# A change to a kernel

A Trainium2 kernel in raw Bass. Each change is traced through the code before it is run; then its result is given, and at the end why.

## The inputs

From the reference program:

~~~python
kernel_name = 'mk_perceiver_d2_seqx_r4_c86b9d'
~~~

The reference program's inputs, by name, type and shape:

~~~text
x: float32 [32, 64, 256]
ctx_768: float32 [32, 256, 192]
mask_BxS2_bk0: bool [32, 256]
L0_xattn_W_q: float32 [256, 512]
L0_xattn_W_k: float32 [192, 512]
L0_xattn_W_v: float32 [192, 512]
L0_xattn_W_o: float32 [512, 256]
L0_xattn_b_o: float32 [256]
L0_attn_wq: float32 [256, 256]
L0_attn_wk_a: float32 [64, 256]
L0_attn_wk_b: float32 [256, 64]
L0_attn_wv_a: float32 [64, 256]
L0_attn_wv_b: float32 [256, 64]
L0_attn_wo: float32 [256, 256]
L0_ffn_weight: float32 [256, 256]
L0_ffn_ln_gamma: float32 [256]
L0_ffn_ln_beta: float32 [256]
L1_xattn_Wq: float32 [256, 256]
L1_xattn_bq: float32 [256]
L1_xattn_Wk: float32 [256, 192]
L1_xattn_bk: float32 [256]
L1_xattn_Wv: float32 [256, 192]
L1_xattn_bv: float32 [256]
L1_xattn_Wo: float32 [256, 256]
L1_xattn_bo: float32 [256]
L1_attn_ln_scale: float32 [256]
L1_attn_ln_bias: float32 [256]
L1_attn_W_hidden: float32 [256, 1024]
L1_attn_b_hidden: float32 [1024]
L1_attn_W_qk: float32 [256, 128]
L1_attn_b_qk: float32 [128]
L1_attn_os_weight: float32 [2, 128]
L1_attn_os_bias: float32 [2, 128]
L1_attn_W_out: float32 [512, 256]
L1_attn_b_out: float32 [256]
L1_ffn_router_w: float32 [160, 256]
L1_ffn_expert_bias: float32 [160]
L1_ffn_w_gate: float32 [160, 128, 256]
L1_ffn_w_down: float32 [160, 256, 128]
L1_ffn_w_gate_shared: float32 [128, 256]
L1_ffn_w_down_shared: float32 [256, 128]
~~~

## The kernel

This version passes the check below. Parts that the changes do not touch are left out, as marked.

~~~python
from contextlib import ExitStack
from math import sqrt
import numpy as np
import concourse.bass as bass
from concourse import mybir
F32 = mybir.dt.float32
I32 = mybir.dt.int32
U32 = mybir.dt.uint32
U8 = mybir.dt.uint8
ALU = mybir.AluOpType
ACT = mybir.ActivationFunctionType
AX = mybir.AxisListType
P = 128
BATCHES, SEQ, DIM = 32, 64, 256
CTX, CDIM = 256, 192
TILES = BATCHES * SEQ // P
H0, D0 = 8, 64
H1, D1 = 16, 16
TOKENS = BATCHES * SEQ
EXPERTS, TOPK, INTER = 160, 8, 128
BLOCKS = -(-((TOKENS * TOPK + EXPERTS * (P - 1)) // P) // 4) * 4
ROWS = BLOCKS * P
PAIRS = TOKENS * TOPK
PAGES = (PAIRS + EXPERTS * (P - 1)) // P
EARLY = 8
PAGE_BITS = 16
WIDE = 272
NEG = -3.4028234663852886e38
class Chain:
    def __init__(self, nc, ctx, eng, name):
        self.eng, self.sem, self.n = eng, ctx.enter_context(nc.semaphore(name)), 0
    def link(self, ins):
        self.n += 1
        ins.then_inc(self.sem, 1)
        self.eng.wait_ge(self.sem, self.n)
    def reset(self):
        if self.n:
            self.eng.sem_clear(self.sem)
        self.n = 0
def constants():
    ident = np.eye(P, dtype=np.float32)
# ... lines 42 to 53 left out
def bc(ap, axis, n):
    shape = list(ap.shape)
    shape[axis] = n
    return ap.broadcast_to(shape)
def phase2_weights(a, sb):
    loads = []
    def const(dst, src):
        loads.append((dst, src))
    def weights(name, rows, cols, p=P):
        w = sb(name, [p, rows // p, cols])
        const(w[:, :, :], a[name].rearrange("(c p) n -> p c n", p=p))
        return w
    def spread(name, n):
        w = sb(name, [P, n])
        const(w[:, :], bc(a[name].rearrange("(a n) -> a n", a=1), 0, P))
        return w
    def column(name, n):
        w = sb(name, [P, n])
        const(w[:, :], a[name])
        return w
    wf = weights("wf", DIM, DIM)
    wqd, wod = weights("wqd", DIM, DIM), weights("wod", DIM, DIM)
# ... lines 76 to 85 left out
    wr, be = weights("wr", DIM, EXPERTS), spread("be", EXPERTS)
# ... lines 87 to 93 left out
    tern = sb("tern", [P, 2, DIM])
    return (tern, wf, wqd, wod, wka, wkb, wva, wvb, bqd, bkd, bvd, bod, lns, lnb, wh, bh, bg, wqk, bqk, osw, osb, wout, bout,
            wgs, wds, wr, be, tri, ones, base, pairs, half), loads
class Turns:
    def __init__(self, nc, sem, name, plan):
        self.name, self.plan = name, plan
        self.sem = {e: sem(f"{name}_{e}") for e in ("pe", "dve", "act", "pool")}
        self.per, self.at = plan.get(name, ({e: 0 for e in self.sem}, {}))
        self.n, self.seen = {}, {}
    def done(self, i, e, ins, event):
        n = self.n.setdefault(i, {k: 0 for k in self.sem})
        n[e] += 1
        assert self.at.get(event, (e, n[e])) == (e, n[e]) and not any(v[e] for k, v in self.n.items() if k > i), (self.name, event, i)
        self.seen[event] = (e, n[e])
        self.plan[self.name] = (n, self.seen)
        ins.then_inc(self.sem[e], 1)
    def wait(self, eng, events, i):
        if i >= 0:
            e, k = max(self.at.get(event, ("pe", 1)) for event in ([events] if isinstance(events, str) else events))
            eng.wait_ge(self.sem[e], i * self.per[e] + k)
def weave(parts):
    due = []
    for start, part in parts:
        due.append([start + next(part), len(due), start, part])
    while due:
        due.sort()
        first = due[0]
        at = next(first[3], None)
        if at is None:
            due.remove(first)
        else:
            first[0] = max(first[0], first[2] + at)
def later_keys(nc, a, G, D, bank, cT, kT, vv, weights, s_ctx):
    pe, act, sp = nc.tensor, nc.scalar, nc.sync
    wka, wkb, wva, wvb, bkd = weights
    def keys_values(i, banks_free=None):
        z = i % 2
        yield -6.24
        G.wait(sp, "v3", i - 2)
        sp.dma_start(cT[z][:, :, :], a["ctx2"][i]).then_inc(s_ctx[z], 16)
        yield 8.64
        pe.wait_ge(s_ctx[z], (i // 2 + 1) * 16)
        if i == 0:
            banks_free()
        for m in range(2):
            D.wait(pe, f"e{4 + m}", i - 1)
            pe.matmul(bank[m][:, :], wka[:, 0, m * P:(m + 1) * P], cT[z][:, 0, :], start=True, stop=False)
        yield 13.06
        for m in range(2):
            r = slice(64 * m, 64 * m + 64)
            G.done(i, "pe", pe.matmul(bank[m][:, :], wkb[r, 0, m * P:(m + 1) * P], cT[z][r, 1, :], start=False, stop=True), f"k{m}")
        for m in range(2):
            yield (1.78, 15.72)[m]
            G.wait(act, f"k{m}", i)
            D.wait(act, "s1", i - 2)
            G.done(i, "act", act.activation(kT[z][:, m, :], bank[m][:, :], ACT.Identity, bias=bkd[:, m:m + 1]), f"k{m}e")
        yield -239.21
        for m in range(2):
            D.wait(pe, f"e{6 + m}", i - 1)
        for t in range(2):
            yield (-151.75, 20.80)[t]
            cols = slice(t * DIM, (t + 1) * DIM)
            for m in range(2):
                q = 2 * m + t
                pe.matmul(bank[2 + m][:, cols], cT[z][:, 0, q * P:(q + 1) * P], wva[:, 0, :], start=True, stop=False)
            for m in range(2):
                q, r = 2 * m + t, slice(64 * m, 64 * m + 64)
                G.done(i, "pe", pe.matmul(bank[2 + m][:, cols], cT[z][r, 1, q * P:(q + 1) * P], wvb[r, 0, :], start=False, stop=True), f"v{q}")
        for m in range(2):
            yield (21.90, -289.55)[m]
            G.wait(act, f"v{2 * m + 1}", i)
            D.wait(act, "pv", i - 2)
            G.done(i, "act", act.copy(vv[z][:, 2 * m:2 * m + 2, :], bank[2 + m][:, :].rearrange("p (c n) -> p c n", c=2)), f"v{m}e")
    return keys_values
def phase2(nc, a, turns, keys_values, routes, rings, sem, bank, X, XN, ident, small, dchain, pool_waits, resident, kT, vv, qs, qb, bg2, sc):
    tops, rates, spots, todo_row, xs_d, xf_d = routes
    ex, pT, xw, slot_id, w, xgT, h, s_rows, s_todo, s_w = rings
    pe, dve, act, pool, sp = nc.tensor, nc.vector, nc.scalar, nc.gpsimd, nc.sync
    ph = ExitStack()
    with ph:
        def sb(name, shape, dt=F32):
            return ph.enter_context(nc.sbuf_tensor(name, shape, dt))
        def pair(name, shape, dt=F32):
            return [sb(f"{name}{z}", shape, dt) for z in range(2)]
        (tern, wf, wqd, wod, wka, wkb, wva, wvb, bqd, bkd, bvd, bod, lns, lnb, wh, bh, bg, wqk, bqk, osw, osb, wout, bout,
         wgs, wds, wr, be, tri, ones, base, pairs, half) = resident
        s_set, s_max = sem("s_set2"), sem("s_max")
        xq = sb("xq", [P, DIM])
        xqT = sb("xqT", [P, 2, P])
        x3 = sb("x3", [P, DIM])
        stC = sb("stC", [P, 16])
        xnC = sb("xnC", [P, DIM])
        xbC = pair("xbC", [P, DIM])
        xT = sb("xTC", [P, 2, P])
        qx = sb("qxC", [P, 2, 2, 2, 64])
        nm = sb("nmC", [P, 8, 2])
        sums = sb("sumsC", [P, 8, 2])
        rec = sb("recC", [P, 8, 2])
        recx = sb("recx", [P, 2, 2, P])
        recT = sb("recT", [P, 512])
        both = sb("bothC", [P, 512])
        oT = sb("oTC", [P, 2, P])
        x4 = sb("x4", [P, DIM])
        stE = sb("stE", [P, 16])
        xbE = sb("xbE", [P, DIM])
        xnE = sb("xnE", [P, 2, DIM])
        xTE = sb("xTE", [P, 2, P])
        qk = sb("qk", [P, 4, P])
        qk2 = sb("qk2", [P, P])
        th, hid = sb("th", [P, 512]), sb("hid", [P, 512])
        gu, gt = sb("gu", [P, 4, P]), sb("gt", [P, 4, P])
        rel = sb("rel", [P, P])
        att = sb("att", [P, P])
        og = sb("og", [P, 512])
        xfT = sb("xfT", [P, 2, P])
        lg = sb("lg", [P, EXPERTS])
        ez = sb("ez", [P, EXPERTS])
        sel = sb("sel", [P, EXPERTS])
        top = sb("top", [P, 8])
        ones_e = sb("ones_e", [P, EXPERTS])
        before = pair("before", [P, EXPERTS])
        need = sb("need", [P, EXPERTS])
        grown = sb("grown", [P, 2, EXPERTS])
        ends = pair("ends", [P, EXPERTS])
        room, lift, origin = sb("room", [P, EXPERTS]), sb("lift", [P, EXPERTS]), base
        fresh = sb("fresh", [P, 2, EXPERTS])
        late = sb("late", [P, EXPERTS])
        spot = sb("spot", [P, 2, EXPERTS])
        whole = sb("whole", [P, TOPK], U32)
        s_common = [sem(f"s_common{z}") for z in range(3)]
# ... lines 224 to 229 left out
        for z in range(2):
            pool.memset(xw[z][:, :, DIM:WIDE], 0.0).then_inc(s_set, 1)
        last_row = pool.to_reg(ROWS - 1)
        pe.transpose(bank[6][0:1, 0:P], sc[:, 7:8], ident[:, :]).then_inc(s_max, 1)
        dve.memset(ones_e[:, :], 1.0).then_inc(s_set, 1)
        dve.tensor_scalar(lift[:, :], origin[:, :], -1.0, float(P), ALU.mult, ALU.add).then_inc(s_set, 1)
        dve.wait_ge(s_max, 1)
        dve.tensor_reduce(sc[0:1, 3:4], bank[6][0:1, 0:P], AX.X, ALU.max).then_inc(s_max, 1)
        pe.wait_ge(s_max, 2)
        pe.matmul(bank[7][:, 0:1], ones[0:1, 0, :], sc[0:1, 3:4], start=True, stop=True).then_inc(s_max, 1)
        dve.wait_ge(s_max, 3)
        link(dve.tensor_copy(sc[:, 2:3], bank[7][:, 0:1]))
        link(dve.reciprocal(sc[:, 3:4], sc[:, 2:3]))
        dve.tensor_scalar(sc[:, 5:6], sc[:, 2:3], float(np.float32(128.0 - 1e-5)) / 128, None, ALU.mult)
        link(dve.tensor_scalar(sc[:, 3:4], sc[:, 3:4], 128.0, None, ALU.mult))
        dve.tensor_scalar(sc[:, 4:5], sc[:, 2:3], sc[:, 1:2], 1.0 / 128, ALU.mult, ALU.mult)
        link(dve.tensor_scalar(sc[:, 6:7], sc[:, 5:6], -1.0, None, ALU.mult))
        dve.tensor_tensor(sc[:, 4:5], sc[:, 4:5], sc[:, 3:4], ALU.mult).then_inc(s_set, 1)
        for e in (pe, dve, pool):
            e.wait_ge(s_set, 9)
        dchain.reset()
        C, D, E, F, R, G = turns
        V, W, Y = (Count(nc, sem, n) for n in ("common_turn", "common_up", "common_down"))
        def halves(b):
            return b[:, 0:2 * P].rearrange("p (c n) -> p c n", c=2)
        def mean_var(S, i, st, x, name, scale=1.0, shift=1e-5):
            link(dve.bn_stats(st[:, 0:6], x))
            link(dve.bn_aggr(st[:, 6:8], st[:, 0:6]))
            S.done(i, "dve", dve.tensor_scalar(st[:, 8:9], st[:, 7:8], scale, shift, ALU.mult, ALU.add), name)
        def power(st):
            return pool.tensor_tensor(st[:, 9:10], st[:, 8:9], small[:, 0:1], ALU.pow)
        def stage_c(i):
            z = i % 2
            yield -11.77
            C.wait(dve, "xqT", i - 1)
            C.done(i, "dve", dve.tensor_scalar(xq[:, :], XN[:, i, :], sc[:, 5:6], sc[:, 6:7], ALU.min, ALU.max), "xq")
            yield -7.02
            C.wait(pe, "xq", i)
            E.wait(pe, "x5", i - 2)
            for c in range(2):
                last = pe.transpose(bank[6][:, c * P:(c + 1) * P], xq[:, c * P:(c + 1) * P], ident[:, :])
            C.done(i, "pe", last, "xqT")
            yield -14.21
            C.wait(act, "xqT", i)
            C.wait(act, "yc", i - 1)
            C.done(i, "act", act.copy(xqT[:, :, :], halves(bank[6])), "xqTe")
            yield 2.95
            C.wait(pe, "xqTe", i)
            for c in range(2):
                last = pe.matmul(bank[6][:, DIM:512], xqT[:, c, :], tern[:, c, :], start=(c == 0), stop=(c == 1))
            C.done(i, "pe", last, "yc")
            yield 7.97
            C.wait(dve, "yc", i)
            C.wait(dve, "xb", i - 1)
            C.done(i, "dve", dve.scalar_tensor_tensor(out=x3[:, :], in0=bank[6][:, DIM:512], scalar=sc[:, 4:5], in1=X[:, i, :],
                                                      op0=ALU.mult, op1=ALU.add), "x3")
            C.wait(dve, "x3", i)
            mean_var(C, i, stC, x3[:, :], "var")
            yield -106.23
            C.wait(pool, "var", i)
            C.done(i, "pool", power(stC), "rstd")
            yield 13.91
            C.wait(dve, "rstd", i)
            C.wait(dve, "xnT", i - 1)
            C.done(i, "dve", dve.tensor_scalar(xnC[:, :], x3[:, :], stC[:, 6:7], stC[:, 9:10], ALU.subtract, ALU.mult), "xn")
            yield -485.69
            E.wait(pool, "x4", i - 2)
            C.wait(pool, "x3", i)
            C.done(i, "pool", pool.tensor_tensor(xbC[z][:, :], x3[:, :], bod[:, :], ALU.add), "xb")
            yield -201.22
            C.wait(pe, "xn", i)
            for c in range(2):
                last = pe.transpose(bank[6][:, c * P:(c + 1) * P], xnC[:, c * P:(c + 1) * P], ident[:, :])
            C.done(i, "pe", last, "xnT")
            yield -104.85
            C.wait(act, "xnT", i)
            C.wait(act, "q", i - 1)
            C.done(i, "act", act.copy(xT[:, :, :], halves(bank[6])), "xT")
            yield -194.16
            C.wait(pe, "xT", i)
            C.wait(pe, "x3", i)
            for m in range(2):
                for c in range(2):
                    last = pe.matmul(bank[6][:, DIM + m * P:DIM + (m + 1) * P], wqd[:, c, m * P:(m + 1) * P], xT[:, c, :],
                                     start=(c == 0), stop=(c == 1))
            C.done(i, "pe", last, "q")
            yield -65.07
            C.wait(act, "q", i)
            D.wait(act, "s1", i - 1)
            for m in range(2):
                src = bank[6][:, DIM + m * P:DIM + (m + 1) * P].rearrange("p (b t) -> p b t", b=2)
                for h in range(2):
                    last = act.activation(qx[:, m, :, h, :], src, ACT.Identity, bias=qb[:, m, h:h + 1], scale=qs[:, h:h + 1])
            C.done(i, "act", last, "qx")
        def scores(i, m):
            z = i % 2
            yield (-2.04, 9.92)[m]
            if m == 0:
                C.wait(pe, "qx", i)
                for name in ("k0e", "k1e", "v0e", "v1e"):
                    G.wait(pe, name, i)
            for b in range(2):
                for hp in range(4):
                    if m and b == 0:
                        D.wait(pe, f"e{hp}", i)
                    rows = slice(32 * hp, 32 * hp + 32)
                    last = pe.matmul(bank[hp][:, 256 * b:256 * b + 256], qx[rows, m, b, :, :].rearrange("p h t -> p (h t)"),
                                     kT[z][rows, m, 256 * b:256 * b + 256], start=True, stop=True)
            D.done(i, "pe", last, f"s{m}")
        def softmax(i, u):
            m, hp, bk = u // 4, u % 4, bank[4 + u % 2]
            yield (1.93, 0.26, 3.70, 5.03, 17.30, 12.36, 24.61, 21.58)[u]
            D.wait(dve, f"s{m}", i)
            D.wait(dve, f"e{u}", i - 1)
            D.done(i, "dve", dve.tensor_reduce(nm[:, u, :], bank[hp][:, :].rearrange("p (b n) -> p b n", b=2), AX.X, ALU.max, negate=True), f"m{u}")
            yield (-96.72, -91.11, -451.19, -70.38, -215.18, -21.59, -177.25, 31.36)[u]
            D.wait(act, f"m{u}", i)
            D.wait(act, f"pT{u}", i - 1)
            D.wait(act, "rec", i - 1)
            for b in range(2):
                last = act.activation(ex[:, u, 256 * b:256 * b + 256], bank[hp][:, 256 * b:256 * b + 256], ACT.Exp,
                                      bias=nm[:, u, b:b + 1], accum_out=sums[:, u, b:b + 1])
            D.done(i, "act", last, f"e{u}")
            yield (8.89, 8.19, 19.27, 16.46, 25.99, 24.06, 27.88, -143.46)[u]
            D.wait(pe, f"e{u}", i)
            if u >= 2:
                D.wait(pe, f"pT{u - 2}e", i)
            elif u == 0:
                D.wait(pe, "norm", i - 1)
            else:
                E.wait(pe, "x4", i - 1)
            for q in range(4):
                last = pe.transpose(bk[:, q * P:(q + 1) * P], ex[:, u, q * P:(q + 1) * P], ident[:, :])
            D.done(i, "pe", last, f"pT{u}")
            yield (-195.07, -564.70, -298.24, -153.99, -98.39, -216.78, -214.27, 21.92)[u]
            eng, en, copy = (act, "act", act.copy) if u % 2 or u == 0 else (dve, "dve", dve.tensor_copy)
            D.wait(eng, f"pT{u}", i)
            D.wait(eng, "pv", i - 1)
            D.done(i, en, copy(pT[:, u, :], bk[:, :]), f"pT{u}e")
        def mix(i):
            z = i % 2
            yield 29.16
            D.wait(dve, [f"e{u}" for u in range(8)], i)
            D.wait(dve, "recx", i - 1)
            D.done(i, "dve", dve.reciprocal(rec[:, :, :], sums[:, :, :]), "rec")
            yield 32.18
            D.wait(pool, "rec", i)
            D.wait(pool, "recT", i - 1)
            for m in range(2):
                for b in range(2):
                    src = bc(rec[:, 4 * m:4 * m + 4, b:b + 1], 2, 2 * D1)
                    last = pool.tensor_tensor(recx[:, m, b, :].rearrange("p (u n) -> p u n", u=4), src,
                                              bc(half[:, :].rearrange("p (o n) -> p o n", o=1), 1, 4), ALU.mult)
            D.done(i, "pool", last, "recx")
            yield -9.85
            D.wait(pe, "pT6e", i)
            D.wait(pe, "pT7e", i)
            for m in range(2):
                for b in range(2):
                    at = (2 * m + b) * P
                    for kc in range(2):
                        q = 2 * b + kc
                        for hp in range(4):
                            u = 4 * m + hp
                            last = pe.matmul(bank[4][32 * hp:32 * hp + 32, at:at + P], vv[z][:, q, 32 * u:32 * u + 32],
                                             pT[:, u, q * P:(q + 1) * P], start=(kc == 0), stop=(kc == 1))
            D.done(i, "pe", last, "pv")
            yield -20.55
            D.wait(pe, "recx", i)
            D.wait(pe, "pT7e", i)
            for m in range(2):
                for b in range(2):
                    last = pe.transpose(bank[5][:, (2 * m + b) * P:(2 * m + b + 1) * P], recx[:, m, b, :], ident[:, :])
            D.done(i, "pe", last, "recT")
            yield 19.44
            D.wait(act, "recT", i)
            D.wait(act, "norm", i - 1)
            D.done(i, "act", act.copy(recT[:, :], bank[5][:, :]), "recTe")
            yield 32.97
            D.wait(dve, "pv", i)
            D.wait(dve, "recTe", i)
            D.done(i, "dve", dve.tensor_tensor(both[:, :], bank[4][:, :], recT[:, :], ALU.mult), "norm")
            D.wait(dve, "norm", i)
            D.wait(dve, "yp", i - 1)
            parts = both[:, :].rearrange("p (m b h t) -> p m b h t", m=2, b=2, h=2)
            for m in range(2):
                last = dve.tensor_tensor(oT[:, m, :].rearrange("p (b t) -> p b t", b=2), parts[:, m, :, 0, :], parts[:, m, :, 1, :], ALU.add)
            D.done(i, "dve", last, "ot")
            yield -418.80
            D.wait(pe, "ot", i)
            D.wait(pe, "recTe", i)
            for c in range(2):
                last = pe.matmul(bank[5][:, 0:DIM], oT[:, c, :], wod[:, c, :], start=(c == 0), stop=(c == 1))
            D.done(i, "pe", last, "yp")
        def stage_e(j):
# ... lines 425 to 435 left out
            E.done(j, "pool", power(stE), "rstda")
            yield -401.92
            E.wait(dve, "xnT", j - 1)
            E.done(j, "dve", dve.scalar_tensor_tensor(out=xnE[:, 0, :], in0=x4[:, :], scalar=stE[:, 6:7], in1=lns[:, :],
                                                      op0=ALU.subtract, op1=ALU.mult), "xc")
            yield -22.48
            E.wait(dve, "xc", j)
            E.wait(dve, "rstda", j)
            E.done(j, "dve", dve.scalar_tensor_tensor(out=xnE[:, 1, :], in0=xnE[:, 0, :], scalar=stE[:, 9:10], in1=lnb[:, :],
                                                      op0=ALU.mult, op1=ALU.add), "xn")
            yield -226.65
            E.wait(pool, "x5", j - 1)
            E.done(j, "pool", pool.tensor_tensor(xbE[:, :], x4[:, :], bout[:, :], ALU.add), "xbE")
            yield -97.34
            E.wait(pe, "xn", j)
            C.wait(pe, "qx", j + 1 if j + 1 < TILES else j)
            E.wait(pe, "x5", j - 1)
            for c in range(2):
                last = pe.transpose(bank[6][:, c * P:(c + 1) * P], xnE[:, 1, c * P:(c + 1) * P], ident[:, :])
            E.done(j, "pe", last, "xnT")
            yield -4.50
            E.wait(act, "xnT", j)
            E.wait(act, "g", j - 1)
            E.done(j, "act", act.copy(xTE[:, :, :], halves(bank[6])), "xT")
            yield -207.82
            E.wait(pe, "xT", j)
            R.wait(pe, "spot", j - 1)
            for c in range(2):
                last = pe.matmul(bank[7][:, 0:P], wqk[:, c, :], xTE[:, c, :], start=(c == 0), stop=(c == 1))
            E.done(j, "pe", last, "qk")
            yield 2.15
            for c in range(2):
                last = pe.matmul(bank[6][:, :], xTE[:, c, :], wh[:, c, 0:512], start=(c == 0), stop=(c == 1))
            E.done(j, "pe", last, "h")
            yield 20.78
            E.wait(act, "qk", j)
            E.wait(act, "qk2", j - 1)
            act.activation(qk[:, 1, :], bank[7][:, 0:P], ACT.Identity, bias=bqk[:, 0:1], scale=0.5)
            E.done(j, "act", act.activation(qk[:, 0, :], bank[7][:, 0:P], ACT.Tanh, bias=bqk[:, 0:1], scale=0.5), "qke")
            yield -91.85
            E.wait(dve, "qke", j)
            E.wait(dve, "sim", j - 1)
# ... lines 478 to 494 left out
            E.wait(act, "hid", j - 1)
            E.done(j, "act", act.activation(th[:, :], hid[:, :], ACT.Tanh, scale=0.5), "th")
            yield 21.63
            E.wait(dve, "th", j)
# ... lines 499 to 527 left out
            yield -7.54
            E.wait(dve, "gt", j)
            E.done(j, "dve", dve.scalar_tensor_tensor(out=gu[:, :, :].rearrange("p c n -> p (c n)"), in0=gt[:, :, :].rearrange("p c n -> p (c n)"), scalar=1.0,
                                                      in1=gu[:, :, :].rearrange("p c n -> p (c n)"), op0=ALU.add, op1=ALU.mult), "gate")
# ... lines 532 to 542 left out
            E.wait(dve, "xbE", j)
            E.done(j, "dve", dve.tensor_tensor(X[:, j, :], bank[6][:, 0:DIM], xbE[:, :], ALU.add), "x5")
            E.wait(dve, "x5", j)
            mean_var(E, j, stE, X[:, j, :], "varf")
            yield 37.99
# ... lines 548 to 550 left out
            E.wait(dve, "rstdf", j)
            F.wait(dve, "xfT", j - 2)
            if j >= 2:
                dve.wait_ge(s_rows[z], j // 2 * 16 * TOPK)
                dve.wait_ge(s_xf[z], j // 2 * 16)
            E.done(j, "dve", dve.tensor_scalar(xw[z][:, 0, 0:DIM], X[:, j, :], stE[:, 6:7], stE[:, 9:10], ALU.subtract, ALU.mult), "xf")
            E.wait(sp, "xf", j)
            sp.dma_start(xf_d.rearrange("(t p) n -> t p n", p=P)[j], xw[z][:, 0, 0:DIM]).then_inc(s_xf[z], 16)
            yield -285.91
            E.wait(pool, "xf", j)
            pool.tensor_copy(xw[z][:, 1:TOPK, 0:DIM], bc(xw[z][:, 0:1, 0:DIM], 1, TOPK - 1))
            E.done(j, "pool", pool.tensor_copy(xw[z][:, :, DIM:DIM + 1].bitcast(U32).rearrange("p k o -> p (k o)"),
                                               pairs[:, j * TOPK:(j + 1) * TOPK]), "xw")
        def grow(j):
            R.wait(pool, "spot", j)
            R.wait(pool, "ids", j - 1)
            pool.tensor_scalar(grown[:, 0, :], need[:, :], float(P), None, ALU.mult)
            step(pool.tensor_tensor(grown[:, 1, :], need[:, :], fresh[:, 1, :], ALU.mult))
            pool.tensor_tensor(room[:, :], room[:, :], grown[:, 0, :], ALU.add)
            pool.tensor_tensor(lift[:, :], lift[:, :], grown[:, 0, :], ALU.add)
            R.done(j, "pool", pool.tensor_tensor(origin[:, :], origin[:, :], grown[:, 1, :], ALU.add), "grown")
        def stage_f(j):
            z = j % 2
            yield 25.59
            E.wait(pe, "xf", j)
            E.wait(pe, "gt", j)
            for c in range(2):
                last = pe.transpose(bank[7][:, c * P:(c + 1) * P], xw[z][:, 0, c * P:(c + 1) * P], ident[:, :])
            F.done(j, "pe", last, "xfT")
            yield -144.34
            F.wait(act, "xfT", j)
            F.wait(act, "lg", j - 1)
            F.done(j, "act", act.copy(xfT[:, :, :], halves(bank[7])), "xfTe")
            yield 29.60
            F.wait(pe, "xfTe", j)
            for c in range(2):
                last = pe.matmul(bank[7][:, DIM:DIM + EXPERTS], xfT[:, c, :], wr[:, c, :], start=(c == 0), stop=(c == 1))
            F.done(j, "pe", last, "lg")
            yield -486.13
            F.wait(dve, "lg", j)
            F.wait(dve, "ez", j - 1)
            F.done(j, "dve", dve.tensor_tensor(lg[:, :], bank[7][:, DIM:DIM + EXPERTS], be[:, :], ALU.add), "lge")
            yield 14.02
            F.wait(act, "lge", j)
            F.wait(act, "sel", j - 1)
            F.done(j, "act", act.activation(ez[:, :], lg[:, :], ACT.Exp, scale=-1.0), "ez")
            yield -355.05
            F.wait(dve, "ez", j)
            link(dve.tensor_scalar(rates[:, j, :], ez[:, :], -1.0, -1.0, ALU.mult, ALU.add))
            link(dve.max(top[:, :], rates[:, j, :]))
            link(dve.match_replace(out=ez[:, :], in_to_replace=top[:, :], in_values=rates[:, j, :], imm_value=1.0))
            R.wait(dve, "rank", j - 1)
            R.wait(dve, "before", j - 1)
            F.done(j, "dve", dve.tensor_scalar(sel[:, :], ez[:, :], 0.0, None, ALU.is_gt), "sel")
            yield -379.03
            F.wait(pool, "sel", j)
            R.wait(pool, "rank", j - 1)
            R.done(j, "pool", pool.tensor_tensor(before[z][:, :], before[1 - z][:, :], sel[:, :], ALU.add), "before")
            yield 34.54
            F.wait(pe, "sel", j)
            F.wait(pe, "lge", j)
            R.wait(pe, "before", j - 1)
            rank, after = bank[7][:, 0:EXPERTS], bank[7][:, 256:256 + EXPERTS]
            pe.matmul(rank, tri[:, 0, :], sel[:, :], start=True, stop=False)
            pe.matmul(rank, ones[:, 0, :], before[1 - z][:, :], start=False, stop=True)
            yield -146.38
            R.wait(pe, "before", j)
            R.done(j, "pe", pe.matmul(after, ones[:, 0, :], before[z][:, :], start=True, stop=True), "rank")
            yield -39.08
            R.wait(dve, "rank", j)
            R.wait(dve, "grown", j - 1)
            link(dve.tensor_tensor(need[:, :], after, room[:, :], ALU.is_gt))
            link(dve.tensor_tensor_scan(ends[z][:, :], ones_e[:, :], need[:, :], ends[1 - z][:, EXPERTS - 1:EXPERTS], ALU.mult, ALU.add))
            link(dve.scalar_tensor_tensor(out=fresh[:, 0, :], in0=ends[z][:, :], scalar=float(P), in1=lift[:, :], op0=ALU.mult, op1=ALU.subtract))
            dve.tensor_tensor(late[:, :], rank, room[:, :], ALU.is_ge)
            link(dve.tensor_tensor(fresh[:, 1, :], fresh[:, 0, :], origin[:, :], ALU.subtract))
            dve.tensor_tensor(spot[:, 0, :], rank, origin[:, :], ALU.add)
            R.done(j, "dve", dve.tensor_tensor(spot[:, 1, :], late[:, :], fresh[:, 1, :], ALU.mult), "spot")
            yield 38.42
            R.wait(dve, "spot", j)
            link(dve.tensor_tensor(spot[:, 0, :], spot[:, 0, :], spot[:, 1, :], ALU.add))
            link(dve.tensor_tensor(spots[:, j, :], spot[:, 0, :], sel[:, :], ALU.mult))
            link(dve.max(tops[:, j, :], spots[:, j, :]))
            link(dve.tensor_scalar(whole[:, :], tops[:, j, :], 1.0, None, ALU.subtract))
            if j >= 2:
                dve.wait_ge(s_rows[z], j // 2 * 16 * TOPK)
            dve.tensor_scalar(slot_id[z][:, :], whole[:, :], (1 << PAGE_BITS) - 1, None, ALU.bitwise_and)
            E.wait(dve, "xw", j)
            R.done(j, "dve", dve.tensor_scalar(xw[z][:, :, DIM + 1:DIM + 2].bitcast(U32).rearrange("p k o -> p (k o)"), whole[:, :], PAGE_BITS, None,
                                               ALU.logical_shift_right), "ids")
            yield 20.80
            if j < TILES - 1:
                grow(j)
            for k in range(TOPK):
                yield (47.60, -147.38, -265.62, -402.66, -929.45, -425.55, -194.73, -197.20)[k]
                R.wait(pool, "ids", j)
                pool.indirect_dma_start(out=xs_d, out_offset=bass.IndirectOffsetOnAxis(ap=slot_id[z][:, k:k + 1], axis=0),
                                        in_=xw[z][:, k, :], in_offset=None, bounds_check=last_row, oob_is_err=False).then_inc(s_rows[z], 16)
            if j == TILES - 1:
                grow(j)
        def first_weights():
            yield -20.90
            sp.wait_ge(s_rows[0], 16 * TOPK)
            with nc.allow_non_contiguous_dma(reason="one word of each page"):
                sp.dma_start(todo_row[0:1, 0:EARLY], page_words(xs_d)[0:1, 0:EARLY, :].rearrange("p q o -> p (q o)")).then_inc(s_todo, 16)
            sp.wait_ge(s_todo, 16)
            D.wait(sp, "pv", TILES - 1)
            for r in range(EARLY):
                load_weights(sp, a, todo_row, r, w[r], s_w[r])
        def common_in():
            for n in range(TILES // 2):
                yield 1.60 * n
                if n == 0:
                    D.wait(sp, [f"pT{u}" for u in range(8)], TILES - 1)
                V.wait(sp, "pe", n - 3)
                for z in range(2):
                    sp.wait_ge(s_xf[z], (n + 1) * 16)
                sp.dma_start(ex[:, 5 + n % 3, :].rearrange("p (g n) -> p g n", g=2), xf_d.rearrange("(q g p) n -> q p g n", g=2, p=P)[n]).then_inc(s_common[n % 3], 16)
        def common_turn():
            for n in range(TILES // 2):
# ... lines 671 to 675 left out
                for z in range(2):
                    for c in range(2):
                        last = pe.transpose(bank[n % 2][:, c * DIM + z * P:c * DIM + (z + 1) * P], ex[:, 5 + n % 3, z * DIM + c * P:z * DIM + (c + 1) * P], ident[:, :])
                V.done("pe", last)
                V.wait(act, "pe", n)
                W.wait(act, "pe", n - 2)
                V.done("act", act.copy(ex[:, n % 2, :], bank[n % 2][:, :]))
        def common_up():
            for n in range(TILES // 2):
                yield 2.20 * n
                V.wait(pe, "act", n)
                W.wait(pe, "act", n - 2)
                for c in range(2):
                    last = pe.matmul(bank[2 + n % 2][:, 0:DIM], wgs[:, c, :], ex[:, n % 2, c * DIM:(c + 1) * DIM], start=(c == 0), stop=(c == 1))
                W.done("pe", last)
                W.wait(act, "pe", n)
                Y.wait(act, "pe", n - 2)
                W.done("act", act.activation(ex[:, 4, n % 2 * DIM:n % 2 * DIM + DIM], bank[2 + n % 2][:, 0:DIM], ACT.Silu))
        def common_down():
            for n in range(TILES // 2):
                yield 2.20 * n
                if n == 0:
                    D.wait(pe, "norm", TILES - 1)
                    E.wait(pe, ("x4", "x5"), TILES - 1)
                W.wait(pe, "act", n)
                Y.wait(pe, "dve", n - 3)
                for z in range(2):
                    at = n % 2 * DIM + z * P
                    last = pe.matmul(bank[4 + n % 3][:, z * DIM:(z + 1) * DIM], ex[:, 4, at:at + P], wds[:, 0, :], start=True, stop=True)
                Y.done("pe", last)
        def common_out():
            for n in range(TILES // 2):
                yield 2.20 * n
                Y.wait(dve, "pe", n)
                Y.done("dve", dve.tensor_tensor(X[:, 2 * n:2 * n + 2, :], bank[4 + n % 3][:, :].rearrange("p (g n) -> p g n", g=2), X[:, 2 * n:2 * n + 2, :], ALU.add))
        period = 42.90
        parts = [(695.07, first_weights()), (724.22, common_in()), (736.69, common_turn()), (741.84, common_up()), (745.96, common_down()), (752.11, common_out())]
        for i in range(TILES):
            parts += [(i * period + 24.00, scores(i, m)) for m in range(2)] + [(i * period + 24.00, softmax(i, u)) for u in range(8)]
            if i:
                parts.append((i * period, keys_values(i)))
            parts += [(i * period, stage_c(i)), (i * period + 24.00, mix(i)), (i * period + 46.00, stage_e(i)), (i * period + 64.00, stage_f(i))]
        weave(parts)
        dchain.reset()
        pool_waits.reset()
    nc.all_engine_barrier()
class Count:
    def __init__(self, nc, sem, name):
        self.sem = {e: sem(f"{name}_{e}") for e in ("pe", "dve", "act")}
    def done(self, e, ins):
        ins.then_inc(self.sem[e], 1)
    def wait(self, eng, e, b):
        if b >= 0:
            eng.wait_ge(self.sem[e], b + 1)
def page_words(xs_d):
    return xs_d.rearrange("(q p) w -> p q w", p=P)[:, :, DIM + 1:DIM + 2]
def load_weights(sp, a, todo_row, q, dst, s_w):
    e = sp.value_load(todo_row[0:1, q:q + 1].bitcast(U32))
    sp.dma_start(dst, a["wexp"][bass.ds(e, 1)].rearrange("a p n -> (a p) n"), bounds_check="skip_entire_dma").then_inc(s_w, 16)
def experts(nc, a, sem, bank, ident, todo_row, xs_d, y_d, X, tops, rates, spots, wts, spare, rings, dchain, out):
    pe, dve, act, pool, sp = nc.tensor, nc.vector, nc.scalar, nc.gpsimd, nc.sync
    DEEP = 8
    UP, DOWN, AHEAD, STRIDE, WEIGHED = 2, 4, 6, 87, 12
    DOUBLES = 16
    ex, pT, xw, slot_id, w, xgT, h, s_rows, s_todo, s_w = rings
    ph = ExitStack()
    with ph:
        xg = ph.enter_context(nc.sbuf_tensor("xg", [P, DOUBLES, 2, WIDE], F32))
        y = ph.enter_context(nc.sbuf_tensor("y", [P, DEEP, DIM], F32))
        zw = ph.enter_context(nc.sbuf_tensor("zw", [P, TILES, TOPK], F32))
        total = ph.enter_context(nc.sbuf_tensor("total", [P, 4, TILES], F32))
        junk = ph.enter_context(nc.sbuf_tensor("junk", [P, 2, EXPERTS], F32))
# ... lines 748 to 753 left out
        T, U, D = (Count(nc, sem, n) for n in ("turn", "up", "down"))
# ... lines 755 to 759 left out
        def load(b):
            z = b % DEEP
            D.wait(sp, "pe", b - DEEP)
            load_weights(sp, a, todo_row, 2 * steps[b // 2] + b % 2, w[z], s_w[z])
        def load_rows(d):
            gone = d - DOUBLES
            if gone >= 0:
                T.wait(act, "pe", 2 * gone + 1)
                b = 2 * gone + 1
                act.wait_ge(s_y[b % DEEP], (b // DEEP + 1) * 16)
            act.dma_start(xg[:, d % DOUBLES, :, :], doubles[steps[d]]).then_inc(s_g[d % DOUBLES], 16)
        def turn(b):
            z, bk = b % DEEP, bank[b % 4]
            d = b // 2
            pe.wait_ge(s_g[d % DOUBLES], (d // DOUBLES + 1) * 16)
            T.wait(pe, "dve", b - 4)
            for c in range(2):
                last = pe.transpose(bk[:, c * P:(c + 1) * P], xg[:, d % DOUBLES, b % 2, c * P:(c + 1) * P], ident[:, :])
            T.done("pe", last)
            T.wait(dve, "pe", b)
            U.wait(dve, "pe", b - DEEP)
            T.done("dve", dve.tensor_copy(xgT[z][:, :, :], bk[:, 0:2 * P].rearrange("p (c n) -> p c n", c=2)))
        def up(b):
            z, bk = b % DEEP, bank[4 + b % 2]
            pe.wait_ge(s_w[z], (b // DEEP + 1) * 16)
            T.wait(pe, "dve", b)
            U.wait(pe, "act", b - 2)
            for c in range(2):
                last = pe.matmul(bk[:, 0:P], w[z][:, c * P:(c + 1) * P], xgT[z][:, c, :], start=(c == 0), stop=(c == 1))
            U.done("pe", last)
            U.wait(act, "pe", b)
            D.wait(act, "pe", b - DEEP)
            U.done("act", act.activation(h[z][:, :], bk[:, 0:P], ACT.Silu))
# ... lines 793 to 824 left out
        def spread(n):
            if n == 0:
                act.wait_ge(s_wts, 1)
            t, k = diags[n // TOPK], n % TOPK
            act.activation(diag[n], ident[:, :], ACT.Copy, scale=wts[:, t, k:k + 1]).then_inc(s_diag, 1)
        for z in range(2):
            sp.wait_ge(s_rows[z], 16 * TOPK * TILES // 2)
# ... lines 832 to 853 left out
        RING = len(g)
# ... lines 855 to 900 left out
        for t in range(TILES):
            n = place[t]
            if sums[t] == "p":
                act.wait_ge(s_mix, n + 1)
                act.copy(X[:, t, :], bank[n % 4][:, 0:DIM]).then_inc(s_copy, 1)
                act.wait_ge(s_copy, n + 1)
                act.dma_start(outs[t], X[:, t, :]).then_inc(s_out, 16)
# ... lines 908 to 913 left out
def phase1_weights(a, sb):
    groups = {"k": [], "q": [], "m": [], "v": [], "o": []}
    def load(group, name, shape, dst, src):
        buf = sb(name, shape)
        groups[group].append((dst(buf), src))
        return buf
# ... lines 920 to 942 left out
def phase1(nc, a, plan, keys_values, sem, bank, X, XN, ident, head, small, dchain, resident, loads, prepared, sc, amaxes, xs_d):
    pe, dve, act, pool, sp = nc.tensor, nc.vector, nc.scalar, nc.gpsimd, nc.sync
    ph = ExitStack()
    with ph:
        def sb(name, shape, dt=F32):
            return ph.enter_context(nc.sbuf_tensor(name, shape, dt))
        def pair(name, shape, dt=F32):
            return [sb(f"{name}{z}", shape, dt) for z in range(2)]
        (wka, wkb, wq, bo, mk, wva, wvb, wo, wraw, wlb, wla, wos, gam, bet, rope, pTB), groups = phase1_weights(a, sb)
        tern, wf, wod = resident[0], resident[1], resident[3]
        bqd, bvd, bod, bg, bqk, cones = (resident[k] for k in (8, 10, 11, 16, 18, 28))
        qs, qb, bg2, both = prepared
# ... lines 955 to 963 left out
        xT = sb("xTA", [P, 2, P])
# ... lines 965 to 994 left out
        def fetch(queue, group):
            for dst, src in groups[group]:
                queue.dma_start(dst, src).then_inc(s_group[group], 16)
        def fetched(eng, group):
            eng.wait_ge(s_group[group], 16 * len(groups[group]))
        act.dma_start(X[:, 0, :], xs[:, 0, :]).then_inc(s_first, 16)
        sp.dma_start(ident[:, :], a["c_ident"]).then_inc(s_id, 16)
        fetch(sp, "k")
        fetch(act, "q")
# ... lines 1004 to 1010 left out
        pool.memset(zeros[:, DIM:DIM + 1].bitcast(U32), PAIRS).then_inc(s_setup, 1)
        pool.memset(zeros[:, DIM + 1:WIDE].bitcast(U32), EXPERTS).then_inc(s_setup, 1)
        for e in (dve, act, pool):
            e.wait_ge(s_setup, 7)
        K, Q, A, B = (Turns(nc, sem, n, plan) for n in ("K", "Q", "A", "B"))
        def mean_var(S, i, st, x, name, scale=1.0, shift=1e-5):
            link(dve.bn_stats(st[:, 0:6], x))
            link(dve.bn_aggr(st[:, 6:8], st[:, 0:6]))
            S.done(i, "dve", dve.tensor_scalar(st[:, 8:9], st[:, 7:8], scale, shift, ALU.mult, ALU.add), name)
        def power(st):
            return pool.tensor_tensor(st[:, 9:10], st[:, 8:9], small[:, 0:1], ALU.pow)
        def keys(i):
# ... lines 1023 to 1032 left out
            if i == 1:
                for dst, src in loads:
                    sp.dma_start(dst, src).then_inc(s_load, 16)
            for p in range(2):
                yield (8.91, -208.03)[p]
# ... lines 1038 to 1049 left out
        def keys_out(i):
            z = i % 2
            for m in range(4):
                yield (17.12, -13.34, 20.53, -44.59)[m]
                K.wait(act, f"k{m}", i)
                A.wait(act, "s1", i - 2)
                K.done(i, "act", act.copy(kT[z][:, m, :], bank[m][:, :]), f"k{m}e")
        def queries(i):
# ... lines 1058 to 1093 left out
            if i == 0:
                fetched(pe, "q")
            Q.wait(pe, "xT", i)
            for m in range(4):
                for c in range(2):
# ... lines 1099 to 1101 left out
            Q.wait(act, "q", i)
            A.wait(act, "s1", i - 1)
            Q.done(i, "act", act.copy(qT[:, :, :], bank[4][:, :].rearrange("p (m n) -> p m n", m=4)), "qT")
        def unit(i, j):
# ... lines 1106 to 1222 left out
        def latent(i):
# ... lines 1224 to 1244 left out
            yield -244.51
            B.wait(pe, "xT", i)
            B.wait(pe, "x2", i - 1)
            if i == 0:
# ... lines 1249 to 1385 left out
        def clearing():
            for i in range(TILES):
                yield 28.0 * i
                if i == 0:
                    act.wait_ge(s_setup, 7)
                act.dma_start(spaces[i], bc(zeros[:, :].rearrange("p (q m) -> p q m", q=1), 1, BLOCKS // TILES)).then_inc(s_clear, 16)
# ... lines 1392 to 1408 left out
        def prepare():
            yield -7.07
            for e in (dve, pe):
                e.wait_ge(s_load, 16 * len(loads))
            dve.tensor_reduce(sc[:, 0:1], wf[:, :, :], AX.XY, ALU.add, apply_absolute_value=True).then_inc(s_prep, 1)
            dve.tensor_scalar(bqd[:, :], bqd[:, :], 0.25, None, ALU.mult).then_inc(s_prep, 1)
            dve.tensor_scalar(bqk[:, :], bqk[:, :], 0.5, None, ALU.mult)
# ... lines 1416 to 1442 left out
        def banks_free():
            for q in range(4):
                A.wait(pe, f"{('low', 'high')[q % 2]}{q // 2}e", TILES - 1)
        period = 33.66
        parts = [(564.85, keys_values(0, banks_free)), (40.00, clearing()), (-96.69, rotate()), (85.08, prepare())]
# ... lines 1448 to 1452 left out
        B.wait(dve, "xn3", TILES - 1)
        dve.tensor_reduce(sc[:, 7:8], amaxes[:, :], AX.X, ALU.max).then_inc(s_prep, 1)
        pe.wait_ge(s_prep, 6)
        sp.wait_ge(s_clear, 16 * TILES)
        dchain.reset()
    nc.all_engine_barrier()
def program(nc, a, out, plan):
    ctx = ExitStack()
    with ctx:
        dve, pool = nc.vector, nc.gpsimd
        def sb(name, shape, dt=F32):
            return ctx.enter_context(nc.sbuf_tensor(name, shape, dt))
        bank = [ctx.enter_context(nc.psum_tensor(f"bank{k}", [P, 512], F32)) for k in range(8)]
        def sem(name):
            return ctx.enter_context(nc.semaphore(name))
        X = sb("X", [P, TILES, DIM])
        XN = sb("XN", [P, TILES, DIM])
        amaxes = sb("amaxes", [P, TILES])
        ident = sb("ident", [P, P])
# ... lines 1472 to 1477 left out
        xs_d = nc.dram_tensor("xs_d", (ROWS, WIDE), F32, kind="Internal").ap()
        xf_d = nc.dram_tensor("xf_d", (TOKENS, DIM), F32, kind="Internal").ap()
        y_d = nc.dram_tensor("y_d", (PAIRS, DIM), F32, kind="Internal").ap()
        resident, loads = phase2_weights(a, sb)
        sc = sb("sc", [P, 8])
        prepared = (sb("qs", [P, 2]), sb("qb", [P, 2, 2]), sb("bg2", [P, 4]), sb("both", [P, 2, P]))
# ... lines 1484 to 1493 left out
        xw = [sb(f"xw{z}", [P, TOPK, WIDE]) for z in range(2)]
# ... lines 1495 to 1498 left out
        rings = (ex, pT, xw, slot_id, w, xgT, h, [sem(f"s_rows_stored{z}") for z in range(2)], sem("s_todo"), [sem(f"s_w{z}") for z in range(8)])
        phase2(nc, a, turns, keys_values, (tops, rates, spots, todo_row, xs_d, xf_d), rings, sem, bank, X, XN, ident, small, dchain, pool_waits, resident,
               kT, vv, *prepared[0:3], sc)
        spare = [buf.rearrange("p m n -> p (m n)") for buf in (cT[0][:, :, :], cT[1][:, :, :], kT[0][:, :, :], kT[1][:, :, :], vv[0][:, :, :], vv[1][:, :, :])]
# ... lines 1503 to 1540 left out
def kernel(**inputs):
    import concourse.bacc as bacc
    from concourse.bass_utils import run_bass_kernel_spmd
    arrays = lay_out(inputs)
    plan = {}
    for _ in range(2):
        nc = bacc.Bacc("TRN2", target_bir_lowering=False, num_devices=1)
        a = {n: nc.dram_tensor(f"in_{n}", v.shape, mybir.dt.from_np(v.dtype), kind="ExternalInput").ap() for n, v in arrays.items()}
        out = nc.dram_tensor("out", (TOKENS, DIM), F32, kind="ExternalOutput").ap()
        program(nc, a, out, plan)
    r = run_bass_kernel_spmd(nc, [{f"in_{n}": v for n, v in arrays.items()}], core_ids=[0])
    return r.results[0]["out"].reshape(BATCHES, SEQ, DIM)
~~~

## The check

Each version is built for the chip and then run in the instruction-level simulator with its race detector on. The run must end, and the outputs must be finite and agree with the reference within bounds. A version can fail by a data race, a semaphore race, a deadlock, NaN or inf, wrong values, a read of memory that it has not written, or a refusal by the build. The simulator fills memory that was never written with NaN and refuses most reads of bytes that still belong to an earlier tile.

## Change 1, to the kernel above

~~~diff
--- before.py
+++ after.py
@@ -185,7 +185,7 @@
         xnC = sb("xnC", [P, DIM])
         xbC = pair("xbC", [P, DIM])
         xT = sb("xTC", [P, 2, P])
-        qx = sb("qxC", [P, 2, 2, 2, 64])
+        qx = pair("qxC", [P, 2, 2, 2, 64])
         nm = sb("nmC", [P, 8, 2])
         sums = sb("sumsC", [P, 8, 2])
         rec = sb("recC", [P, 8, 2])
@@ -265,30 +265,30 @@
             C.done(i, "dve", dve.tensor_scalar(xq[:, :], XN[:, i, :], sc[:, 5:6], sc[:, 6:7], ALU.min, ALU.max), "xq")
             yield -7.02
             C.wait(pe, "xq", i)
-            E.wait(pe, "x5", i - 2)
-            for c in range(2):
-                last = pe.transpose(bank[6][:, c * P:(c + 1) * P], xq[:, c * P:(c + 1) * P], ident[:, :])
+            D.wait(pe, "norm", i - 2)
+            for c in range(2):
+                last = pe.transpose(bank[4][:, c * P:(c + 1) * P], xq[:, c * P:(c + 1) * P], ident[:, :])
             C.done(i, "pe", last, "xqT")
             yield -14.21
             C.wait(act, "xqT", i)
             C.wait(act, "yc", i - 1)
-            C.done(i, "act", act.copy(xqT[:, :, :], halves(bank[6])), "xqTe")
-            yield 2.95
+            C.done(i, "act", act.copy(xqT[:, :, :], halves(bank[4])), "xqTe")
+            yield -9.00
             C.wait(pe, "xqTe", i)
             for c in range(2):
-                last = pe.matmul(bank[6][:, DIM:512], xqT[:, c, :], tern[:, c, :], start=(c == 0), stop=(c == 1))
+                last = pe.matmul(bank[4][:, DIM:512], xqT[:, c, :], tern[:, c, :], start=(c == 0), stop=(c == 1))
             C.done(i, "pe", last, "yc")
-            yield 7.97
+            yield -6.00
             C.wait(dve, "yc", i)
             C.wait(dve, "xb", i - 1)
-            C.done(i, "dve", dve.scalar_tensor_tensor(out=x3[:, :], in0=bank[6][:, DIM:512], scalar=sc[:, 4:5], in1=X[:, i, :],
+            C.done(i, "dve", dve.scalar_tensor_tensor(out=x3[:, :], in0=bank[4][:, DIM:512], scalar=sc[:, 4:5], in1=X[:, i, :],
                                                       op0=ALU.mult, op1=ALU.add), "x3")
             C.wait(dve, "x3", i)
             mean_var(C, i, stC, x3[:, :], "var")
             yield -106.23
             C.wait(pool, "var", i)
             C.done(i, "pool", power(stC), "rstd")
-            yield 13.91
+            yield -1.00
             C.wait(dve, "rstd", i)
             C.wait(dve, "xnT", i - 1)
             C.done(i, "dve", dve.tensor_scalar(xnC[:, :], x3[:, :], stC[:, 6:7], stC[:, 9:10], ALU.subtract, ALU.mult), "xn")
@@ -299,27 +299,27 @@
             yield -201.22
             C.wait(pe, "xn", i)
             for c in range(2):
-                last = pe.transpose(bank[6][:, c * P:(c + 1) * P], xnC[:, c * P:(c + 1) * P], ident[:, :])
+                last = pe.transpose(bank[4][:, c * P:(c + 1) * P], xnC[:, c * P:(c + 1) * P], ident[:, :])
             C.done(i, "pe", last, "xnT")
             yield -104.85
             C.wait(act, "xnT", i)
             C.wait(act, "q", i - 1)
-            C.done(i, "act", act.copy(xT[:, :, :], halves(bank[6])), "xT")
+            C.done(i, "act", act.copy(xT[:, :, :], halves(bank[4])), "xT")
             yield -194.16
             C.wait(pe, "xT", i)
             C.wait(pe, "x3", i)
             for m in range(2):
                 for c in range(2):
-                    last = pe.matmul(bank[6][:, DIM + m * P:DIM + (m + 1) * P], wqd[:, c, m * P:(m + 1) * P], xT[:, c, :],
+                    last = pe.matmul(bank[4][:, DIM + m * P:DIM + (m + 1) * P], wqd[:, c, m * P:(m + 1) * P], xT[:, c, :],
                                      start=(c == 0), stop=(c == 1))
             C.done(i, "pe", last, "q")
             yield -65.07
             C.wait(act, "q", i)
-            D.wait(act, "s1", i - 1)
+            D.wait(act, "s1", i - 2)
             for m in range(2):
-                src = bank[6][:, DIM + m * P:DIM + (m + 1) * P].rearrange("p (b t) -> p b t", b=2)
+                src = bank[4][:, DIM + m * P:DIM + (m + 1) * P].rearrange("p (b t) -> p b t", b=2)
                 for h in range(2):
-                    last = act.activation(qx[:, m, :, h, :], src, ACT.Identity, bias=qb[:, m, h:h + 1], scale=qs[:, h:h + 1])
+                    last = act.activation(qx[z][:, m, :, h, :], src, ACT.Identity, bias=qb[:, m, h:h + 1], scale=qs[:, h:h + 1])
             C.done(i, "act", last, "qx")
         def scores(i, m):
             z = i % 2
@@ -333,7 +333,7 @@
                     if m and b == 0:
                         D.wait(pe, f"e{hp}", i)
                     rows = slice(32 * hp, 32 * hp + 32)
-                    last = pe.matmul(bank[hp][:, 256 * b:256 * b + 256], qx[rows, m, b, :, :].rearrange("p h t -> p (h t)"),
+                    last = pe.matmul(bank[hp][:, 256 * b:256 * b + 256], qx[z][rows, m, b, :, :].rearrange("p h t -> p (h t)"),
                                      kT[z][rows, m, 256 * b:256 * b + 256], start=True, stop=True)
             D.done(i, "pe", last, f"s{m}")
         def softmax(i, u):
@@ -356,6 +356,7 @@
                 D.wait(pe, f"pT{u - 2}e", i)
             elif u == 0:
                 D.wait(pe, "norm", i - 1)
+                C.wait(pe, "qx", min(i + 1, TILES - 1))
             else:
                 E.wait(pe, "x4", i - 1)
             for q in range(4):
@@ -448,8 +449,7 @@
             E.done(j, "pool", pool.tensor_tensor(xbE[:, :], x4[:, :], bout[:, :], ALU.add), "xbE")
             yield -97.34
             E.wait(pe, "xn", j)
-            C.wait(pe, "qx", j + 1 if j + 1 < TILES else j)
-            E.wait(pe, "x5", j - 1)
+            F.wait(pe, "lge", j - 1)
             for c in range(2):
                 last = pe.transpose(bank[6][:, c * P:(c + 1) * P], xnE[:, 1, c * P:(c + 1) * P], ident[:, :])
             E.done(j, "pe", last, "xnT")
@@ -459,7 +459,7 @@
             E.done(j, "act", act.copy(xTE[:, :, :], halves(bank[6])), "xT")
             yield -207.82
             E.wait(pe, "xT", j)
-            R.wait(pe, "spot", j - 1)
+            R.wait(pe, "spot", j - 2)
             for c in range(2):
                 last = pe.matmul(bank[7][:, 0:P], wqk[:, c, :], xTE[:, c, :], start=(c == 0), stop=(c == 1))
             E.done(j, "pe", last, "qk")
@@ -573,23 +573,22 @@
             z = j % 2
             yield 25.59
             E.wait(pe, "xf", j)
-            E.wait(pe, "gt", j)
-            for c in range(2):
-                last = pe.transpose(bank[7][:, c * P:(c + 1) * P], xw[z][:, 0, c * P:(c + 1) * P], ident[:, :])
+            for c in range(2):
+                last = pe.transpose(bank[6][:, c * P:(c + 1) * P], xw[z][:, 0, c * P:(c + 1) * P], ident[:, :])
             F.done(j, "pe", last, "xfT")
             yield -144.34
             F.wait(act, "xfT", j)
             F.wait(act, "lg", j - 1)
-            F.done(j, "act", act.copy(xfT[:, :, :], halves(bank[7])), "xfTe")
+            F.done(j, "act", act.copy(xfT[:, :, :], halves(bank[6])), "xfTe")
             yield 29.60
             F.wait(pe, "xfTe", j)
             for c in range(2):
-                last = pe.matmul(bank[7][:, DIM:DIM + EXPERTS], xfT[:, c, :], wr[:, c, :], start=(c == 0), stop=(c == 1))
+                last = pe.matmul(bank[6][:, DIM:DIM + EXPERTS], xfT[:, c, :], wr[:, c, :], start=(c == 0), stop=(c == 1))
             F.done(j, "pe", last, "lg")
             yield -486.13
             F.wait(dve, "lg", j)
             F.wait(dve, "ez", j - 1)
-            F.done(j, "dve", dve.tensor_tensor(lg[:, :], bank[7][:, DIM:DIM + EXPERTS], be[:, :], ALU.add), "lge")
+            F.done(j, "dve", dve.tensor_tensor(lg[:, :], bank[6][:, DIM:DIM + EXPERTS], be[:, :], ALU.add), "lge")
             yield 14.02
             F.wait(act, "lge", j)
             F.wait(act, "sel", j - 1)
@@ -606,9 +605,9 @@
             F.wait(pool, "sel", j)
             R.wait(pool, "rank", j - 1)
             R.done(j, "pool", pool.tensor_tensor(before[z][:, :], before[1 - z][:, :], sel[:, :], ALU.add), "before")
-            yield 34.54
+            yield 48.00
             F.wait(pe, "sel", j)
-            F.wait(pe, "lge", j)
+            E.wait(pe, "gt", min(j + 1, TILES - 1))
             R.wait(pe, "before", j - 1)
             rank, after = bank[7][:, 0:EXPERTS], bank[7][:, 256:256 + EXPERTS]
             pe.matmul(rank, tri[:, 0, :], sel[:, :], start=True, stop=False)
@@ -714,7 +713,7 @@
             parts += [(i * period + 24.00, scores(i, m)) for m in range(2)] + [(i * period + 24.00, softmax(i, u)) for u in range(8)]
             if i:
                 parts.append((i * period, keys_values(i)))
-            parts += [(i * period, stage_c(i)), (i * period + 24.00, mix(i)), (i * period + 46.00, stage_e(i)), (i * period + 64.00, stage_f(i))]
+            parts += [(i * period - 15.00, stage_c(i)), (i * period + 24.00, mix(i)), (i * period + 46.00, stage_e(i)), (i * period + 64.00, stage_f(i))]
         weave(parts)
         dchain.reset()
         pool_waits.reset()
~~~

### Trace

1. The diff, hunk by hunk.
- `qx` becomes `pair("qxC", ...)`: two SBUF buffers of 2*2*2*64*4 = 2048 bytes per partition each.
- `stage_c`: every PSUM use moves from bank 6 to bank 4. The wait `E x5 i-2` becomes `D norm i-2`. Three yields move. The `qx` write goes to `qx[z]` behind `s1 i-2`.
- `scores` reads `qx[z]`.
- `softmax` u == 0 gains `C.wait(pe, "qx", min(i + 1, TILES - 1))`.
- `stage_e`: xnT (bank 6) waits `F lge j-1` in place of C qx and E x5. qk (bank 7) waits `R spot j-2`.
- `stage_f`: xfT, lg and lge move from bank 7 to bank 6, and the `gt` wait is dropped. The rank yield becomes 48.00, and rank waits `gt min(j+1, 15)`.
- `stage_c` starts 15 earlier.
Parts of `stage_e` and the two weights functions are left out.

2. `qx` pair. `z = i % 2` is set in both `stage_c` and `scores`. Tile 2 rewrites `qx[0]` behind s1(0), tile 15 rewrites `qx[1]` behind s1(13), and `scores` waits `C qx i`. No stale or unwritten read. Growth is 2 KiB; the full total cannot be formed.

3. Weave times, relative to tile i at 42.90*i. `weave` takes the maximum of the current time and start + yield. With start -15 the steps of `stage_c` are:
- xq at -26.77.
- xqT, xqTe and yc at -22.02.
- x3 and rstd at -21.00.
- xn through qx at -16.00.

norm(i-2) is at -85.80 + 24 + 32.97 = -28.83, so the new norm wait points backward. pT0(i-1) is at -42.90 + 24 + 8.89 = -10.01, later than qx(i) at -16.00, so its new wait also points backward. Neither can hang. At i = 15 the min gives 15, a qx that exists.

4. Bank 4 within one tile. PE yc waits `xqTe`. PE xnT waits xn, which follows x3 on the DVE. PE q waits xT and x3. The act writes of `qx[z]` wait q. Inside a tile PE never writes bank 4 while another engine reads it.

5. Bank 4 between `stage_c` and attention, middle tile i = 5. The users in order are norm(3), then stage_c(5), then pT0(4). PE waits norm(3) before xqT(5), and pT0(4) waits qx(5). Later even units chain through `pT{u-2}e`, and pv follows `pT6e`. That part holds.

6. Bank 4 between consecutive tiles of `stage_c`: is xqT(i) held behind qx(i-1), whose act instructions read `bank[4][:, DIM + m * P:...]`? The waits on xqT(i) itself are only `C xq i` and `D norm i-2`. Neither names qx(i-1), but an earlier wait on the PE queue can carry it.
- i = 5: pT0(3) waits qx(4). It sits on PE at -42.90 - 10.01 = -52.91, ahead of xqT(5) at -22.02. Covered.
- i = 2: pT0(0), at 24 + 8.89 = 32.89 absolute, waits qx(1). xqT(2) is at 63.78. Covered.
- i = 15: pT0(13) waits qx(14). Covered.
- i = 1: pT0(-1) does not exist. The only other PE wait on qx(0) is in `scores(0, 0)`, at 24 - 2.04 = 21.96 absolute. xqT(1) is at 42.90 - 22.02 = 20.88. The transposes are therefore issued before that wait.

7. Can anything else order xqT(1) after qx(0)? `D.wait(pe, "norm", -1)` emits nothing, since `wait` acts only for i >= 0. xq(1) on the DVE waits xqT(0) and follows xn(0) in the queue; no printed DVE instruction there waits qx(0). No other part is due before 20.88: `keys_values(1)` starts at 36.66, `scores(0)` at 21.96, and `stage_e(0)` is built with start 46, with its first yield left out. That yield cannot plausibly be near -25, because the stage consumes yp(0), issued at 56.97.
Before the change xqT(1) was at 35.88, after the scores wait at 21.96, so the move of start and yield is what loses the order.

8. Do the two overlap in time? PE issues q(0) and then xqT(1). xq(1) depends only on xqT(0) and sits behind xn(0) on the DVE, so it is finished early or nearly so. Act starts four activations on bank 4 columns 256 to 511 when q(0) completes. At that moment PE transposes into columns 0 to 255 of the same bank, on all partitions. The columns are disjoint, but the Trainium skill's PSUM page says that two engines on one bank and quadrant at once collide even at disjoint columns, and that hardware does not arbitrate. yc(1) is safe: it waits xqTe(1), which follows qx(0) in the act FIFO.

9. Bank 6. xfT(j) waits xf(j), which follows the x5 read on the DVE. lg waits xfTe. xnT(j+1) waits lge(j), due at 93.60. The initial xnT waits for no lge, and the s_max use precedes it through `s_set`. No conflict is printed.

10. Bank 7. rank(j) moves to 112.00, which is 23.10 into stage_e(j+1), and waits gt(j+1). qk(j+2) waits spot(j), a matching rotation. The g and gt lines are left out, so whether gt(j+1) is issued before 23.10 cannot be read. If it were later, PE could hang. This stays open and is not the basis of the verdict. In R, the pool order before (93.60) then grown (112.00) stays the same on every tile, and before(j+1) is at 136.50, so the assert in `done` holds.

11. Weighing. The certain fault is at tile 1: xqT(1) writes bank 4 while qx(0) reads it, with no wait between them, and close enough in time to collide. It is met near the start of the phase. A hang through gt is only possible. Values would probably be right if the collision went unnoticed. The forecast is a PSUM bank conflict reported as a data race.

Verdict before the run: it fails with a data race (chance of passing: 9 in 100).

### Result

The version failed with a data race.

~~~text
PsumBankConflict: PSUM bank conflict (core 0): Activation READ(bank4) and the earlier PE WRITE(bank4) both use PSUM bank 4, partitions 0-31, and nothing orders them: the earlier instruction is PE instruction #2333 and engine Activation is only synchronized with PE instructions through #2331.
Prior Instruction I-6975 :  PE Matmult out=[dt.float32@bank4_set+128:[[512, 128], [1, 128]]] in=[dt.float32@ident_set:[[128, 128], [1, 128]], dt.float32@xq_set+128:[[256, 128], [1, 128]]] start_tensor_calc=True stop_tensor_calc=True is_transpose=True tile_size=(128, 128) tile_position=(0, 0)  update:S[C_pe]++1
Current Instruction I-6967 : ACT Activation wait:S[C_pe]>=4 out=[dt.float32@qxC0_set:[[512, 128], [128, 2], [1, 64]]] in=[dt.float32@bank4_set+256:[[512, 128], [1, 128]], dt.float32@qb_set:[[4, 128], [1, 1]], dt.float32@qs_set:[[2, 128], [1, 1]], 0] func=ActivationFunctionType.Identity 
~~~

## Trying a fix

Steps 6 and 7 found this. PE #2333 is the c = 1 transpose of `xqT(1)` (bank4+128, xq+128). The Activation waiting C_pe>=4, hence `q(0)` at #2331, is the first `qx(0)` read (bank4+256, qxC0). `xqT(i)` needs a PE wait on `qx(i-1)`.

~~~diff
--- before.py
+++ after.py
@@ -266,4 +266,5 @@
             yield -7.02
             C.wait(pe, "xq", i)
+            C.wait(pe, "qx", i - 1)
             D.wait(pe, "norm", i - 2)
             for c in range(2):
~~~

The wait holds both transposes of tile 1 behind the last read of `qx(0)`; later tiles already had that order through `pT0(i-2)`. It cannot hang by itself: `qx(i-1)` is queued earlier and needs only `q(i-1)` and `s1(i-3)`. No buffer or increment is added. The main remaining risk is the left-out place of `gt(j+1)` against `rank(j)` at 23.10, then the SBUF total. Passing is more likely than not. Chance of passing: 80 in 100.

The patched version passed the check.

The run confirms that the build fits and that no race or hang remains in the simulator; the patched version was not run on a chip. The patch cures the fault and gives up just the overlap of `xqT(1)` with `qx(0)`. "needs only `q(i-1)` and `s1(i-3)`" names the printed waits alone; `qx(i-1)` also stands behind earlier work on the in-order ACT queue. The printed code shows no other place to mend.

## Why change 1 failed

The Trainium skill's PSUM page gives the rule: two engines may not use one bank and quadrant without an order, even at disjoint columns. In the first kernel xqT(1), then in bank 6, stood at 35.88, behind the wait for qx(0) that scores(0, 0) puts on the PE queue.

A chip would be at risk too: by that page the hardware does not arbitrate, raises an error, and colliding reads mostly return wrong data (not run).

The trace in hindsight. The forecast was right. Steps 6 to 8 decided it.

Step 7 has one false phrase, "the move of start and yield": the xqT yield is -7.02 before and after, so the start shift of 15 alone moves it from 35.88 to 20.88.

Step 11's "Values would probably be right if the collision went unnoticed" is also unsupported: by the same page colliding reads mostly return wrong data, disjoint columns included.

Step 7 guessed at the left-out first yield of `stage_e`; the message bears the conclusion out. Step 10 left the gt wait open on left-out lines. The patched version keeps that wait and ends, so the possible hang is not there in the simulator.

To carry over. When a stage starts earlier, whether or not its PSUM bank changes too, check each reuse of the bank, the first trip's included: a wait that later trips inherit from another part's queue position may not yet be issued, as xqT(1) here preceded scores(0, 0).
